# Split of embedding lookups between one-hot matmuls and indirect gathers in the last half-batch of a DLRM tower kernel

A Trainium2 kernel in raw Bass, reviewed for correctness before it was run.

## The reference

~~~python
import numpy as np
import jax
import jax.numpy as jnp
def _softmax(x, axis=-1):
    return jax.nn.softmax(x, axis=axis)
def _gelu(x):
    return jax.nn.gelu(x, approximate=True)
def _silu(x):
    return jax.nn.silu(x)
def _sigmoid(x):
    return jax.nn.sigmoid(x)
def _layernorm(x, axis=-1, eps=1e-05):
    m = jnp.mean(x, axis=axis, keepdims=True)
    v = jnp.var(x, axis=axis, keepdims=True)
    return (x - m) / jnp.sqrt(v + eps)
def _scatter_add(tgt, idx, src, axis=0):
    return tgt.at[idx].add(src)
def _segment_sum(src, seg, n):
    return jax.ops.segment_sum(src, seg, n)
kernel_name = 'mk_dlrm_tower_d1_rec_r8_2d8ee4'
def setup_inputs(seed: int=0):
    np.random.seed(seed)
    _w = jnp.asarray
    def _rec_inputs():
        import jax
        import jax.numpy as jnp
        _tk = jax.random.key(seed)
        dense_ctx = jax.random.normal(jax.random.fold_in(_tk, 190), (2048, 16), jnp.float32)
        ids = jnp.stack([jax.random.randint(jax.random.fold_in(_tk, 200 + f), (2048,), 0, v, jnp.int32) for f, v in enumerate([12500, 1250, 1250, 125000, 1000, 1250, 12500, 1000, 12500, 125000, 1000, 12500, 1250, 1000, 125000, 1000])], axis=1)
        tbl_0 = 0.05 * jax.random.normal(jax.random.fold_in(_tk, 500 + 0), (12500, 16), jnp.float32)
        tbl_1 = 0.05 * jax.random.normal(jax.random.fold_in(_tk, 500 + 1), (1250, 16), jnp.float32)
        tbl_2 = 0.05 * jax.random.normal(jax.random.fold_in(_tk, 500 + 2), (1250, 16), jnp.float32)
        tbl_3 = 0.05 * jax.random.normal(jax.random.fold_in(_tk, 500 + 3), (125000, 16), jnp.float32)
        tbl_4 = 0.05 * jax.random.normal(jax.random.fold_in(_tk, 500 + 4), (1000, 16), jnp.float32)
        tbl_5 = 0.05 * jax.random.normal(jax.random.fold_in(_tk, 500 + 5), (1250, 16), jnp.float32)
        tbl_6 = 0.05 * jax.random.normal(jax.random.fold_in(_tk, 500 + 6), (12500, 16), jnp.float32)
        tbl_7 = 0.05 * jax.random.normal(jax.random.fold_in(_tk, 500 + 7), (1000, 16), jnp.float32)
        tbl_8 = 0.05 * jax.random.normal(jax.random.fold_in(_tk, 500 + 8), (12500, 16), jnp.float32)
        tbl_9 = 0.05 * jax.random.normal(jax.random.fold_in(_tk, 500 + 9), (125000, 16), jnp.float32)
        tbl_10 = 0.05 * jax.random.normal(jax.random.fold_in(_tk, 500 + 10), (1000, 16), jnp.float32)
        tbl_11 = 0.05 * jax.random.normal(jax.random.fold_in(_tk, 500 + 11), (12500, 16), jnp.float32)
        tbl_12 = 0.05 * jax.random.normal(jax.random.fold_in(_tk, 500 + 12), (1250, 16), jnp.float32)
        tbl_13 = 0.05 * jax.random.normal(jax.random.fold_in(_tk, 500 + 13), (1000, 16), jnp.float32)
        tbl_14 = 0.05 * jax.random.normal(jax.random.fold_in(_tk, 500 + 14), (125000, 16), jnp.float32)
        tbl_15 = 0.05 * jax.random.normal(jax.random.fold_in(_tk, 500 + 15), (1000, 16), jnp.float32)
        _rk = jax.random.fold_in(_tk, 7)
        r_x0 = -0.000233584 + 0.999828 * jax.random.normal(jax.random.fold_in(_rk, 101), (2048, 39, 16), jnp.float32)
        W_top1 = 0.0606339 * jax.random.normal(jax.random.fold_in(_tk, 801), (272, 512), jnp.float32)
        W_top2 = 0.0441942 * jax.random.normal(jax.random.fold_in(_tk, 802), (512, 256), jnp.float32)
        W_top3 = 0.0625 * jax.random.normal(jax.random.fold_in(_tk, 803), (256, 1), jnp.float32)
        b_top1 = jnp.zeros((512,), jnp.float32)
        b_top2 = jnp.zeros((256,), jnp.float32)
        return (dense_ctx, ids, tbl_0, tbl_1, tbl_2, tbl_3, tbl_4, tbl_5, tbl_6, tbl_7, tbl_8, tbl_9, tbl_10, tbl_11, tbl_12, tbl_13, tbl_14, tbl_15, r_x0, W_top1, b_top1, W_top2, b_top2, W_top3)
    dense_ctx, ids, tbl_0, tbl_1, tbl_2, tbl_3, tbl_4, tbl_5, tbl_6, tbl_7, tbl_8, tbl_9, tbl_10, tbl_11, tbl_12, tbl_13, tbl_14, tbl_15, r_x0, W_top1, b_top1, W_top2, b_top2, W_top3 = _rec_inputs()
    def _L0_rec_setup():
        import jax, jax.numpy as jnp
        import numpy as np
        B, S, F, D, K = (1024, 16, 39, 16, 16)
        key = jax.random.key(seed)
        k1, k2, k3, k4, k5 = jax.random.split(key, 5)
        xl = jax.random.normal(k1, (B, S, D), dtype=jnp.float32)
        x0 = jax.random.normal(k2, (B, F, D), dtype=jnp.float32)
        w = jnp.broadcast_to(jnp.eye(D, dtype=jnp.float32), (K, D, D)) + 0.02 * jax.random.normal(k3, (K, D, D), dtype=jnp.float32)
        alpha = jnp.ones((S * F, K), dtype=jnp.float32) + 0.02 * jax.random.normal(k4, (S * F, K), dtype=jnp.float32)
        hv = jnp.ones((K, D, 1), dtype=jnp.float32) + 0.02 * jax.random.normal(k5, (K, D, 1), dtype=jnp.float32)
        return {'xl': xl, 'x0': x0, 'w': w, 'alpha': alpha, 'hv': hv}
    _L0_rec_all = _L0_rec_setup()
    _L0_rec_in = {k: v for k, v in _L0_rec_all.items() if k in ('w', 'alpha', 'hv')}
    del _L0_rec_all
    return {'dense_ctx': dense_ctx, 'ids': ids, 'tbl_0': tbl_0, 'tbl_1': tbl_1, 'tbl_2': tbl_2, 'tbl_3': tbl_3, 'tbl_4': tbl_4, 'tbl_5': tbl_5, 'tbl_6': tbl_6, 'tbl_7': tbl_7, 'tbl_8': tbl_8, 'tbl_9': tbl_9, 'tbl_10': tbl_10, 'tbl_11': tbl_11, 'tbl_12': tbl_12, 'tbl_13': tbl_13, 'tbl_14': tbl_14, 'tbl_15': tbl_15, 'r_x0': r_x0, 'W_top1': W_top1, 'b_top1': b_top1, 'W_top2': W_top2, 'b_top2': b_top2, 'W_top3': W_top3, 'L0_rec_w': _L0_rec_in['w'], 'L0_rec_alpha': _L0_rec_in['alpha'], 'L0_rec_hv': _L0_rec_in['hv']}
def reference(dense_ctx, ids, tbl_0, tbl_1, tbl_2, tbl_3, tbl_4, tbl_5, tbl_6, tbl_7, tbl_8, tbl_9, tbl_10, tbl_11, tbl_12, tbl_13, tbl_14, tbl_15, r_x0, W_top1, b_top1, W_top2, b_top2, W_top3, L0_rec_w, L0_rec_alpha, L0_rec_hv):
    import jax
    import jax.numpy as jnp
    def _L0_rec_ref(xl, x0, w, alpha, hv):
        import jax, jax.numpy as jnp
        import numpy as np
        B, S, F, D, K = (1024, 16, 39, 16, 16)
        b, s, d = xl.shape
        f = x0.shape[1]
        A = jnp.repeat(x0, s, axis=1)
        Bm = jnp.repeat(xl, f, axis=2).reshape(b, s * f, d)
        out = jnp.einsum('bnh,bnd,nk,khd,kd->bkh', A, Bm, alpha, w, hv[..., 0])
        return out
    e = jnp.stack([tbl_0[ids[:, 0]], tbl_1[ids[:, 1]], tbl_2[ids[:, 2]], tbl_3[ids[:, 3]], tbl_4[ids[:, 4]], tbl_5[ids[:, 5]], tbl_6[ids[:, 6]], tbl_7[ids[:, 7]], tbl_8[ids[:, 8]], tbl_9[ids[:, 9]], tbl_10[ids[:, 10]], tbl_11[ids[:, 11]], tbl_12[ids[:, 12]], tbl_13[ids[:, 13]], tbl_14[ids[:, 14]], tbl_15[ids[:, 15]]], axis=1)
    z = _L0_rec_ref(e, r_x0, L0_rec_w, L0_rec_alpha, L0_rec_hv)
    z = z.reshape(z.shape[0], -1)
    h = jnp.concatenate([z, dense_ctx], axis=1)
    h = jnp.maximum(h @ W_top1 + b_top1, 0.0)
    h = jnp.maximum(h @ W_top2 + b_top2, 0.0)
    y = h @ W_top3
    return y
_drawn_inputs = setup_inputs
def setup_inputs(seed=0):
    import zlib
    import numpy as np
    out = dict(_drawn_inputs(seed))
    spreads = {'b_top1': (0.0, 0.1), 'b_top2': (0.0, 0.1)}
    factors = {}
    for name, (base, spread) in spreads.items():
        noise = np.random.default_rng([zlib.crc32(name.encode()), seed]).standard_normal(out[name].shape)
        drawn = base * np.exp(spread * noise) if base else spread * noise
        out[name] = jnp.asarray(drawn.astype(out[name].dtype))
    for name, factor in factors.items():
        out[name] = (out[name] * factor).astype(out[name].dtype)
    return out
~~~

## The kernel before

This version passed the check below.

Parts that the change does not touch are left out, as marked.

~~~python
from contextlib import ExitStack
import concourse.bass as bass
from concourse import mybir
B, F, S, D, K = 2048, 39, 16, 16, 16
P = 128
HB = 256
NH = B // HB
CH = 2 * HB
NCH = B // CH
UNITS = 2 * ((F + 7) // 8)
BT = CH // P
NT = B // P
FT = (F + 7) // 8
HP = D // 2
QH = HP // 2
CW = 8
ZW = 2 * K
H1, H2 = 512, 256
VOCAB = [12500, 1250, 1250, 125000, 1000, 1250, 12500, 1000, 12500, 125000, 1000, 12500, 1250, 1000, 125000, 1000]
TP = 125
HOT = [4, 1, 2, 5, 12, 7, 10, 13, 15]
N_FIRST = 4
N_LAST = 7
KT = {f: VOCAB[f] // TP for f in HOT}
KT_AT = {f: sum(KT[g] for g in HOT[:n]) for n, f in enumerate(HOT)}
KT_ALL = sum(KT.values())
PACKS = [HOT[:N_FIRST], HOT[N_FIRST:]]
TABLE_LOADS = [[(0, 112), (112, TP)], [(0, TP)]]
PACK_K = [sum(KT[f] for f in pack) for pack in PACKS]
SIZES = [(0, 1, 8), (1, 5, 10), (5, 9, 8)]
assert all(KT[f] == size for lo, hi, size in SIZES for f in HOT[lo:hi])
SIZE_OF = {f: n for n, (lo, hi, _) in enumerate(SIZES) for f in HOT[lo:hi]}
SUMS = [[1, 2, 4, 5], [7, 10, 13, 12, 15]]
SUM_RUNS = [[(0, 2, 2, 3)], [(0, 3, 1, 3), (3, 2, 1, 3)]]
LAST_RUNS = [SUM_RUNS[0], [(0, 2, 1, 3), (3, 1, 1, 1)]]
SUM_W = 5 * D
def end_hot(n):
    return N_LAST if n == NH - 1 else len(HOT)
def hot_with(k, lo, hi):
    having = [j for j in range(lo, hi) if KT[HOT[j]] > k]
    assert having == list(range(having[0], having[-1] + 1))
    return having[0], having[-1] + 1
UH = FT
UNIT_OF = [0, 1, 4, 2, 3]
FILL_OF = [0, 0, 1, 2, 2]
FILL_STEPS = [[0, 1], [2], [3, 4]]
FILL_BLOCKS = [[0, 1], [4], [2, 3]]
X_TILES = 3
STEP_TILE = [0, 0, 1, 2, 2]
LAST_STEP = [1, 2, 4]
TILE_LOADS = [1, 2, 1]
TILE_ROWS = [32, 16, 32]
TILE_AT = [0, 64, 32]
X_ROWS = sum(TILE_ROWS)
NX = 5
NPROD = 4
NPLANE = 9
Y_TILES, QT = 4, 32
GATHERED = [[[f for f in fs if f not in HOT[:end_hot(n)]] for fs in ([0, 1, 2, 3, 4, 5, 6], [13, 14, 15], [7, 8, 9, 10, 11, 12])] for n in range(NH)]
FILL_PACK = [max([p for p, pack in enumerate(PACKS[:2]) for f in pack if f < top]) for top in (7, 16, 16)]
def _windows():
    found = []
    for ft in range(FT):
        fs = range(8 * ft, min(8 * ft + 8, F))
        found.append(next((base, inner) for base in range(S * D) for inner in range(4, 9)
                          if all(0 <= 256 * f // F - (base + 13 * (f % 8 // 2) + inner * (f % 2))
                                 and (256 * f + 255) // F - (base + 13 * (f % 8 // 2) + inner * (f % 2)) < CW
                                 for f in fs)))
    return found
WINDOWS = _windows()
def window_start(f):
    base, inner = WINDOWS[f // 8]
    return base + 13 * (f % 8 // 2) + inner * (f % 2)
EC = max(window_start(f) for f in range(8 * FT)) + CW
assert max(window_start(f) for f in range(16)) + CW <= 7 * D and min(window_start(f) for f in range(32, F)) >= 13 * D
AT_IDENT, AT_H_MASK, AT_K_MASK, AT_ROW = 0, P, 3 * P, 3 * P + K
N_CONSTS = AT_ROW + len(SIZES)
STEPS = UH * NH
BEFORE = -1
PLANES = {}
for _lo, _hi in [(0, N_FIRST), (N_FIRST, len(HOT))]:
    for _k in range(max(KT[f] for f in HOT[_lo:_hi])):
        PLANES.setdefault(BEFORE, []).append((0, *hot_with(_k, _lo, _hi), _k))
PLANES[0] = [PLANES[BEFORE].pop()]
KEEPS = {}
for _n in range(1, NH):
    _steps = range(1, 3) if _n == 1 else range(4, 7) if _n == 2 else range(7, 11) if _n == 3 else range(UH * (_n - 1) - 4, UH * (_n - 1) + 1)
    _most = max(KT.values())
    for _k in range(_most):
        PLANES.setdefault(_steps[_k * len(_steps) // _most], []).append((_n, *hot_with(_k, 0, end_hot(_n)), _k))
    KEEPS[_steps[-1] + (1 if _n == 1 else 2)] = _n
ALL_PLANES = [plane for s in sorted(PLANES) for plane in PLANES[s]]
PLANE_AT = {(n, lo, k): at for at, (n, lo, hi, k) in enumerate(ALL_PLANES)}
PLANES_BY = {n: max(at for at, plane in enumerate(ALL_PLANES) if plane[0] == n) + 1 for n in range(NH)}
FIRST_PLANES = sum(n == 0 and lo < N_FIRST for n, lo, hi, k in ALL_PLANES)
def kept_at(n, p):
    return p + 1 if n == 0 else n + 2
PE_IDS = 4
JOBS = {BEFORE: [("ids", n, j) for n in range(2) for j in range(0, len(HOT), 2)]}
for _n in range(2, PE_IDS):
    for _j in range(0, len(HOT), 2):
        JOBS.setdefault(2 * _n - 3 + _j // 5, []).append(("ids", _n, _j))
FIRST_JOBS = N_FIRST // 2
IDS_JOBS = (len(HOT) + 1) // 2
for _n in range(NH):
    for _t, _job in [(0, ("l1", _n, 0)), (1, ("l1", _n, 1)), (2, ("l2", _n, 0)), (4, ("l2", _n, 1)), (5, ("l3", _n, 0))]:
        JOBS.setdefault(min(UH * (_n + 1) + _t, STEPS), []).append(_job)
for _s in range(UH, STEPS + 1):
    JOBS.get(_s, []).sort(key=lambda job: job[1])
ALL_JOBS = [job for s in sorted(JOBS) for job in JOBS[s]]
JOB_AT = {job: n for n, job in enumerate(ALL_JOBS)}
def last_ids(n):
    return max(JOB_AT[job] for job in JOB_AT if job[:2] == ("ids", n))
IDLE_TURNS = {(0, 1): 4, (0, 2): 10, (1, 0): 10}
CONTRACTS = {2: [0, 1], 3: [2], 4: [3], 5: [4]}
for _n in range(1, NH):
    CONTRACTS[UH * _n + 3] = [UH * _n, UH * _n + 1, UH * _n + 2]
    CONTRACTS[UH * _n + 5] = [UH * _n + 3, UH * _n + 4]
GATHERS_AFTER = [-1, 1, 2]
IDS_REL = {UH * (n - 1) - 7: n for n in range(PE_IDS, NH)}
def x0_loads(tile):
    return sum(TILE_LOADS[was % X_TILES] for was in range(tile % NX, tile + 1, NX))
CB = 8
CW1, CX = H1 // CB, B // CB
def program(nc, t):
    fp32, bf16, fp16, i32 = mybir.dt.float32, mybir.dt.bfloat16, mybir.dt.float16, mybir.dt.int32
    ALU, ACT = mybir.AluOpType, mybir.ActivationFunctionType
    AX = mybir.AxisListType
    ctx = ExitStack()
    with ctx:
        def sb(name, shape, dt):
            return ctx.enter_context(nc.sbuf_tensor(name, shape, dt))
        def sem(name):
            return ctx.enter_context(nc.semaphore(name))
        banks = [ctx.enter_context(nc.psum_tensor(f"bank{n}", [P, 512], fp32)) for n in range(8)]
        win_bank, o_bank, z_bank, t_bank = banks[0:3], banks[3:5], banks[5], banks[6:8]
        consts = sb("consts", [P, N_CONSTS], fp32)
        ident = consts[:, AT_IDENT:AT_IDENT + P]
        h8_mask = consts[:, AT_H_MASK:AT_H_MASK + 2]
        h4_mask = sb("h4_mask", [P, 2], fp32)
        k_mask = consts[:, AT_K_MASK:AT_K_MASK + K]
        alpha = sb("alpha", [P, FT, K], fp32)
        row_of = sb("row_of", [P, len(SIZES)], fp32)
        id8 = sb("id8", [len(HOT), len(HOT)], fp32)
        alpha_r = sb("alpha_r", [P, 2, FT, K], fp32)
        alpha_p = sb("alpha_p", [P, FT, 3, 3 * K], bf16)
        w_hv = sb("w_hv", [P, 2, D + 1], fp32)
        v_dk = sb("v_dk", [P, 2, D], fp32)
        v_diag = sb("v_diag", [P, 2, 2 * P], fp32)
        m_w = sb("m_w", [P, UH, 2 * P], fp32)
        table = sb("table", [TP, KT_ALL, D], fp32)
        parts = sb("parts", [TP, KT_ALL, 3, D], bf16)
        ids_all = sb("ids_all", [P, NT, S], i32)
        ids_half = sb("ids_half", [len(HOT), B], fp16)
        pick = sb("pick", [len(HOT), len(HOT)], fp16)
        ids_b = sb("ids_b", [P, 2, len(HOT), HB], fp16)
        onehot = sb("onehot", [TP, NPLANE, len(HOT), HB], bf16)
        e = sb("e", [P, NT, EC], fp32)
        e_cols = sb("e_cols", [P, 2, 2, UH * P], fp32)
        x0 = sb("x0", [P, NX, HP * HB], fp32)
        warm = sb("warm", [P, 2], fp32)
        prod = sb("prod", [P, NPROD, HP * HB], fp32)
        spare = prod[:].rearrange("p a c -> p (a c)")
        n_win = FT * D // 2 * P // 2
        at_win = 2 * HP * HB
        windows_c = spare[:, at_win:at_win + n_win].bitcast(bf16).rearrange("p (g d c) -> p g d c", g=FT, d=D // 2)
        assert at_win + n_win <= NPROD * HP * HB
        first_rest = [prod[0:TP, 1, n * PACK_K[0] * D:(n + 1) * PACK_K[0] * D].rearrange("p (k d) -> p k d", d=D) for n in range(2)]
        zeros = sb("zeros", [P, 512], bf16)
        neg_ident = sb("neg_ident", [TP, TP], bf16)
        tower = sb("tower", [P, 10 * HB], fp32)
        h1 = tower[:, 0:4 * HB].rearrange("p (a c) -> p a c", a=H1 // P)
        h2 = tower[:, 4 * HB:6 * HB].rearrange("p (a c) -> p a c", a=H2 // P)
        z_t = tower[:, 6 * HB:10 * HB].rearrange("p (n a c) -> p n a c", n=2, a=2)
        ids_hot = tower[0:len(HOT), 0:B].bitcast(i32)
        ab_t = tower[:, 0:2 * FT * P].rearrange("p (s m) -> p s m", s=2)
        ctx_x = sb("ctx_x", [32 + D, B], fp32)
        ctx_w = sb("ctx_w", [32 + D, H1], fp32)
        w1_z = sb("w1_z", [P, 2, H1], fp32)
        w2 = sb("w2", [P, H1 // P, H2], fp32)
        b_w3 = sb("b_w3", [P, (H1 + 2 * H2) // P], fp32)
        b1, b2, w3 = b_w3[:, 0:H1 // P], b_w3[:, H1 // P:(H1 + H2) // P], b_w3[:, (H1 + H2) // P:]
        w3_col = sb("w3_col", [P, H2 // P, QT], fp32)
        y_rows = sb("y_rows", [P, 2, HB // Y_TILES], fp32)
        in_ids = sem("in_ids")
        in_ids_0 = sem("in_ids_0")
        in_ids_hot = sem("in_ids_hot")
        in_row = sem("in_row")
        in_id8 = sem("in_id8")
        ids_stored = sem("ids_stored")
        in_ids_b = {n: sem(f"in_ids_b_{n}") for n in range(PE_IDS, NH)}
        ids_rel = sem("ids_rel")
        w3_cleared = sem("w3_cleared")
        w3_set = sem("w3_set")
        pick_made = sem("pick_made")
        in_h4 = sem("in_h4")
        in_consts = sem("in_consts")
        in_w_hv = sem("in_w_hv")
        in_alpha = sem("in_alpha")
        in_win = [sem(f"in_win_{n}") for n in range(2)]
        in_table = [sem(f"in_table_{p}") for p in range(2)]
        in_tower = sem("in_tower")
        in_b_w3 = sem("in_b_w3")
        in_ctx = sem("in_ctx")
        in_x0 = [sem(f"in_x0_{slot}") for slot in range(NX)]
        gathered = [[sem(f"gathered_{n}_{j}") for j in range(3)] for n in range(NH)]
        y_stored = [sem(f"y_stored_{n}") for n in range(2)]
        warm_set = sem("warm_set")
        ids_cast = sem("ids_cast")
        padded = sem("padded")
        v_made = sem("v_made")
        v_spread = sem("v_spread")
        alpha_split = sem("alpha_split")
        alpha_rest = sem("alpha_rest")
        table_split = sem("table_split")
        neg_made = sem("neg_made")
        table_rest = sem("table_rest")
        first_left = sem("first_left")
        zeros_set = sem("zeros_set")
        ab_summed = sem("ab_summed")
        alpha_cleared = sem("alpha_cleared")
        ab_t_kept = sem("ab_t_kept")
        m_summed = sem("m_summed")
# ... lines 224 to 234 left out
        N_TOWER_LOADS, N_CTX_LOADS = 2, 4
        block = ctx.enter_context(nc.Block())
        ab_bank = [win_bank[1], win_bank[1], win_bank[2], win_bank[2], win_bank[2]]
        M_SUMS = [([4], win_bank[1]), ([0, 1], z_bank), ([2, 3], win_bank[2])]
        ab_at, in_bank = [0, P, 0, P, 2 * P], [2, 2, 5, 5, 5]
        _first_k = KT[HOT[N_FIRST]]
        TABLES_LEFT = [(slice(KT_AT[HOT[N_FIRST]], KT_AT[HOT[N_FIRST]] + _first_k), o_bank[1][0:TP, 0:_first_k * D].rearrange("p (k d) -> p k d", d=D)),
# ... lines 242 to 760 left out
def kernel(**inputs):
# ... lines 762 to 783 left out
    t = {name.removesuffix("_dram"): nc.dram_tensor(name, value.shape, mybir.dt.from_np(value.dtype), kind="ExternalInput").ap()
         for name, value in arrays.items()}
    t["ids_half"] = nc.dram_tensor("ids_half_dram", (S, B), mybir.dt.float16).ap()
    t["w1_ctx_parts"] = nc.dram_tensor("w1_ctx_parts_dram", (3, D, CB, CW1 + CX), mybir.dt.bfloat16).ap()
    out = nc.dram_tensor("out_dram", (B, 1), mybir.dt.float32, kind="ExternalOutput").ap()
# ... lines 789 to 792 left out
~~~

## The change

Nine small-vocabulary tables, listed in `HOT`, are looked up with one-hot planes and matmuls; the remaining tables come through indirect gathers. The last block of 256 rows used the matmul path for only the first `N_LAST` hot features and gathered the others. The change sets `N_LAST` to 9, so every block treats all nine hot features the same way. The last block then issues fewer gathers, and the planes and gather lists follow through `end_hot(n)`.

~~~diff
--- before.py
+++ after.py
@@ -19,9 +19,9 @@
 VOCAB = [12500, 1250, 1250, 125000, 1000, 1250, 12500, 1000, 12500, 125000, 1000, 12500, 1250, 1000, 125000, 1000]
 TP = 125
 HOT = [4, 1, 2, 5, 12, 7, 10, 13, 15]
 N_FIRST = 4
-N_LAST = 7
+N_LAST = 9
 KT = {f: VOCAB[f] // TP for f in HOT}
 KT_AT = {f: sum(KT[g] for g in HOT[:n]) for n, f in enumerate(HOT)}
 KT_ALL = sum(KT.values())
 PACKS = [HOT[:N_FIRST], HOT[N_FIRST:]]
~~~

## The check

The check is the build for the chip, then a run in the instruction-level simulator with its race detector on. The run must end, and the outputs must be finite and agree with the reference within bounds. The ways it can end:

A. it passes
B. a data race: two accesses to the same memory (SBUF, PSUM or DRAM) that nothing orders, a PSUM bank conflict among them
C. a semaphore race: a wait that different increments can meet, or an increment or clear that is not ordered with a wait and can change what the wait sees
D. deadlock or hang: instructions wait on each other for ever, whether the build finds the cycle, the simulator stops, or the run times out
E. NaN or inf turns up in an output or on the way
F. wrong values: finite, but they differ from the reference by more than the check allows
G. a read of memory that was never written or still holds another tile's data, or an access out of bounds
H. the build refuses the kernel: no space, an operand or instruction that the hardware rules do not allow, or a check of the builder such as low-precision accumulation
I. the chip stops the program with an error

## The review, before the run

**What changes.** `NH` is 8, so `end_hot(7)` goes from 7 to 9. Block 7 used matmuls for `[4, 1, 2, 5, 12, 7, 10]` and now adds 13 and 15. `GATHERED[7]` goes from `[0,3,6],[13,14,15],[8,9,11]` to `[0,3,6],[14],[8,9,11]`. Features 13 and 15 must therefore reach `e` from PSUM in block 7.

**Planes.** `hot_with(k, 0, 9)` gives (0, 9) for k < 8 and (1, 5) for k = 8 and 9. Both ranges are contiguous, so the assert holds. There were ten planes for block 7 before and there are ten now. `PLANES`, `PLANE_AT`, `PLANES_BY` and the `KEEPS` step therefore keep their positions. The ring of `NPLANE = 9` slots sees the same sequence, with wider writes. `onehot` has `len(HOT)` rows, so index 8 is in bounds. Safe.

**Table parts.** `KT_ALL` is 80, and `parts` holds all nine tables for blocks 0 to 6 already. Nothing new has to be loaded. Safe.

**PSUM width.** `SUM_W = 5 * D` is 80 columns, and earlier blocks already sum all five features of `SUMS[1]`. Safe.

**ids.** `ids_b` has nine rows per slot. Blocks from `PE_IDS` on receive them by DMA under `in_ids_b[n]`. The change is harmless if that load covers all nine rows or follows `end_hot`. A literal 7 would leave block 5's ids in the two-slot ring for features 13 and 15, which means wrong values.

**Gather counts.** `gathered[7][1]` now receives one feature's gathers instead of three. A wait derived from `len(GATHERED[n][j])` follows. A literal count would hang. The table's form suggests it is derived.

**Evacuation, the place of least trust.** The copies from PSUM into `e` are described by hand-written runs, not by `end_hot`. `SUMS[1]` is `[7, 10, 13, 12, 15]`.

- `SUM_RUNS[1] = [(0, 3, 1, 3), (3, 2, 1, 3)]` reads as 7, 10, 13 and then 12, 15.
- `LAST_RUNS = [SUM_RUNS[0], [(0, 2, 1, 3), (3, 1, 1, 1)]]` reads as 7, 10 and then 12. It is exactly the list for `N_LAST = 7`, and the change leaves it as it was.

If block 7 selects `LAST_RUNS` by `n == NH - 1`, as `end_hot` itself does, the matmuls sum 13 and 15 in PSUM and nothing copies them out. The gathers no longer supply them either.

`e` is `[P, NT, EC]`, with its own tiles per batch block. Tiles 14 and 15 would thus have columns 208–223 and 240–255 never written. No earlier block's data lies there. `padded` most likely covers only the columns past `S * D`, not these.

Those columns enter `e_cols` and the windows for the later field groups; the header assert places f ≥ 32 at columns from `13 * D` up. In the simulator the unwritten bytes are NaN. They would spread through the contraction into z for the last 256 rows and then through the tower.

The escape is a selection by `end_hot(n) < len(HOT)`, in which case `LAST_RUNS` is dead and block 7 behaves like block 6. That line is not shown. A builder assert comparing the runs with `SUMS` would stop the build instead, but none stands beside these tables.

**Races and semaphores.** No plane count, job or slot changes. Extra matmuls in block 7 sit inside a group already guarded for blocks 0 to 6. Low risk.

**Numerics.** The one-hot route with three bf16 parts already passes for 13 and 15 in seven blocks.

The mismatch between `N_LAST` and `LAST_RUNS` decides the forecast. NaN is the likelier first report over an explicit refusal of an unwritten read, since unwritten memory is NaN-filled.

A 0.29, B 0.03, C 0.02, D 0.04, E 0.37, F 0.07, G 0.13, H 0.04, I 0.01

Forecast: E

## The result

The version read memory that it had not written, or went out of bounds.

~~~text
RuntimeError: Attempt to read data for sbuf tensor e (id: 24) accessed memory that's partially uninitialized
~~~

## The repair

A later version passed the same check. Against the failing version:

~~~diff
--- before.py
+++ after.py
@@ -26,19 +26,19 @@
 KT_ALL = sum(KT.values())
 PACKS = [HOT[:N_FIRST], HOT[N_FIRST:]]
 TABLE_LOADS = [[(0, 112), (112, TP)], [(0, TP)]]
 PACK_K = [sum(KT[f] for f in pack) for pack in PACKS]
 SIZES = [(0, 1, 8), (1, 5, 10), (5, 9, 8)]
 assert all(KT[f] == size for lo, hi, size in SIZES for f in HOT[lo:hi])
 SIZE_OF = {f: n for n, (lo, hi, _) in enumerate(SIZES) for f in HOT[lo:hi]}
 SUMS = [[1, 2, 4, 5], [7, 10, 13, 12, 15]]
 SUM_RUNS = [[(0, 2, 2, 3)], [(0, 3, 1, 3), (3, 2, 1, 3)]]
-LAST_RUNS = [SUM_RUNS[0], [(0, 2, 1, 3), (3, 1, 1, 1)]]
+LAST_RUNS = SUM_RUNS
 SUM_W = 5 * D
 def end_hot(n):
     return N_LAST if n == NH - 1 else len(HOT)
 def hot_with(k, lo, hi):
     having = [j for j in range(lo, hi) if KT[HOT[j]] > k]
     assert having == list(range(having[0], having[-1] + 1))
     return having[0], having[-1] + 1
 UH = FT
 UNIT_OF = [0, 1, 4, 2, 3]
~~~

## Why

**The fault.** Two constants describe the last block of 256 rows, and only one was changed. `N_LAST = 9` governs which features count as hot in block 7, through `return N_LAST if n == NH - 1 else len(HOT)`. `LAST_RUNS = [SUM_RUNS[0], [(0, 2, 1, 3), (3, 1, 1, 1)]]` is a literal that still fits the old value 7.

**The gather side.** With `N_LAST = 7`, `HOT[:7]` is 4, 1, 2, 5, 12, 7, 10. The second gather list of block 7 was `[13, 14, 15]`, so the gathers filled features 13 and 15. With 9, the filter `if f not in HOT[:end_hot(n)]` removes both, and the list becomes `[14]`.

**The matmul side.** `SUMS[1]` is `[7, 10, 13, 12, 15]`. `SUM_RUNS[1]` holds `(0, 3, 1, 3)`, three features stepping by 3 from position 0 (7, 10, 13), and `(3, 2, 1, 3)`, two from position 3 (12, 15). The second list of `LAST_RUNS` takes two from position 0 (7, 10) and one from position 3 (12). Features 13 and 15 are in neither run.

So in block 7 no gather and no copy out of PSUM writes those two features. With 16 columns per feature they are columns 208–223 and 240–255 of `e`, in batch tiles 14 and 15 (rows 1792–2047). Each batch tile has its own place in `e`, declared `[P, NT, EC]`, so no earlier block's data lies there.

**The message.** The interaction needs those columns. Field f uses columns `256 * f // F` to `(256 * f + 255) // F`; for f = 31 that is 203 to 210, and every later field starts at 210 or above. A read of `e` that takes a whole field group, in either of the last two groups, therefore covers written columns (feature 12 or 14, for example) and unwritten ones. That matches "partially uninitialized" for "sbuf tensor e".

**The repair.** `LAST_RUNS = SUM_RUNS` gives block 7 the same copies as blocks 0 to 6. It is the only changed line, and `N_LAST` stays 9. The repair does not clear or pad the hole in `e`, so this is a cure: the missing columns receive looked-up values. The repaired version passed the comparison with the reference, so with no other line changed, and if the runs drive only the copies, the sums for 13 and 15 were already right in PSUM and only the copy was missing. It also shows that block 7 really selects `LAST_RUNS`; had that list been dead, the repair would have changed nothing.

The other lines in the repair's hunk are context. The planes, the `KEEPS` steps and the gather counts needed no correction.

**Not settled.** The instruction that made the refused read is not named, nor the exact bytes. The lines that apply the runs are left out above, so the meaning of the four numbers is inferred from how they fit `SUMS`.

## On a chip

Yes, by the code: the unwritten columns feed the interaction for the last 256 batch rows, so those rows would be computed from whatever bytes SBUF held. Nothing shown says what SBUF holds at that point, so whether the result would be finite is open; nothing in the code shown would raise an error.

## The review in hindsight

The review named the cause and chose another letter. It worked out that `LAST_RUNS` is "exactly the list for `N_LAST = 7`", that 13 and 15 are neither copied nor gathered, and that columns 208–223 and 240–255 of tiles 14 and 15 stay unwritten. All of that agrees with the result and the repair.

The step that went wrong is the last: "NaN is the likelier first report over an explicit refusal of an unwritten read, since unwritten memory is NaN-filled." It assumed that the read would be let through and that the NaN would surface downstream.

The question was how the version fails first. The review's own chain began with a read of never-written `e` columns and reached z and the tower only after it. Any refusal at the read comes before a NaN in a result, so once that hole was established G deserved more than 0.13 against 0.37 for E.

It also kept 0.29 for A, on the chance that `LAST_RUNS` was chosen by `end_hot(n) < len(HOT)`. The selecting line is left out above, so that doubt could not be closed.

## What to carry to other kernels

When a constant moves work from one path to another, list for each affected output range which path writes it after the change, and look for ranges that neither writes. Literal tables that spell out a special case, such as run lists for a last block, do not follow the constant; recompute them by hand against the new value, or derive them from it. When such a hole lies in memory that was never written and is read, the simulator may object at that read, as it did here, before any NaN reaches an output; in a reused buffer the hole holds old data instead, which can give wrong values.
